# A change to a kernel

A Trainium2 kernel in raw Bass for eight cores. Each change is traced through the code before it is run; then its result is given, and at the end why.

## The inputs

From the reference program:

~~~python
kernel_name = 'mk_adj_preln_d1_adj_r2_ec2c25'
_drawn_inputs = setup_inputs
def setup_inputs(seed: int=0):
    np.random.seed(seed)
    _w = jnp.asarray
    def _rec_inputs():
        import jax
        import jax.numpy as jnp
        _gk = jax.random.key(seed)
        x = 7.22e-05 + 1 * jax.random.normal(jax.random.fold_in(_gk, 1), (32, 256, 1024), jnp.float32)
        _w = (1.0 + jnp.arange(256, dtype=jnp.float32)) ** (-0.5)
        _w = _w / _w.mean()
        _pij = jnp.clip(0.03125 * _w[:, None] * _w[None, :], 0.0, 1.0)
        _a = jax.random.uniform(jax.random.fold_in(_gk, 2), (256, 256)) < _pij
        _a = jnp.logical_or(_a, jnp.swapaxes(_a, -1, -2))
        _a = jnp.logical_or(_a, jnp.eye(256, dtype=bool))
        _af = _a.astype(jnp.float32)
        _af = _af * jax.random.uniform(jax.random.fold_in(_gk, 3), (256, 256), jnp.float32, 0.05, 0.0885215)
        adj = _af
        return (x, adj)
    x, adj = _rec_inputs()
    def _L0_gnn_setup():
        import jax, jax.numpy as jnp
        import numpy as np
        B, S, N = (8, 256, 1024)
        HID = 256
        K = 8
        def _construct_adj(x, k):
            Bn, Sn, Nn = x.shape
            fv = x.mean(axis=1)
            nf = fv / jnp.linalg.norm(fv, axis=1, keepdims=True)
            sim = nf[:, :, None] * nf[:, None, :]
            kk = min(k, Nn - 1)
            _, idx = jax.lax.top_k(sim, kk + 1)
            idx = idx[..., 1:]
            b_ix = jnp.arange(Bn)[:, None, None]
            r_ix = jnp.arange(Nn)[None, :, None]
            adj = jnp.zeros((Bn, Nn, Nn), x.dtype).at[b_ix, r_ix, idx].set(1.0)
            adj = jnp.maximum(adj, jnp.swapaxes(adj, 1, 2))
            d = jnp.arange(Nn)
            adj = adj.at[:, d, d].set(1.0)
            return adj
        def _gc(x, adj, W, b):
            deg = adj.sum(axis=2, keepdims=True)
            deg = jnp.where(deg == 0, jnp.ones_like(deg), deg)
            h = x @ W.T + b
            return jnp.einsum('bij,bjh->bih', adj / deg, h)
        key = jax.random.key(seed)
        k0, k1, k2 = jax.random.split(key, 3)
        x = jax.random.normal(k0, (B, S, N), jnp.float32)
        W1 = jax.random.normal(k1, (HID, S), jnp.float32) * 0.02
        b1 = jnp.zeros((HID,), jnp.float32)
        W2 = jax.random.normal(k2, (S, HID), jnp.float32) * 0.02
        b2 = jnp.zeros((S,), jnp.float32)
        return {'x': x, 'W1': W1, 'b1': b1, 'W2': W2, 'b2': b2}
    _L0_gnn_all = _L0_gnn_setup()
    _L0_gnn_in = {k: v for k, v in _L0_gnn_all.items() if k in ('b1', 'b2')}
    del _L0_gnn_all
    return {'x': x, 'adj': adj, 'L0_gnn_b1': _L0_gnn_in['b1'], 'L0_gnn_b2': _L0_gnn_in['b2']}
def setup_inputs(seed=0):
    import zlib
    import numpy as np
    out = dict(_drawn_inputs(seed))
    spreads = {'L0_gnn_b1': (0.0, 0.403), 'L0_gnn_b2': (0.0, 0.1)}
    factors = {}
    for name, (base, spread) in spreads.items():
        noise = np.random.default_rng([zlib.crc32(name.encode()), seed]).standard_normal(out[name].shape)
        drawn = base * np.exp(spread * noise) if base else spread * noise
        out[name] = jnp.asarray(drawn.astype(out[name].dtype))
    for name, factor in factors.items():
        out[name] = (out[name] * factor).astype(out[name].dtype)
    return out
~~~

## The kernel

This version passes the check below. Parts that the changes do not touch are left out, as marked.

~~~python
import concourse.bass as bass
from concourse import mybir
from contextlib import ExitStack
CORES = 8
def adjacency_gnn_kernel(nc, x, adj, b1, b2, out):
    F32 = mybir.dt.float32
    F16 = mybir.dt.float16
    U32 = mybir.dt.uint32
    I32 = mybir.dt.int32
    ALU = mybir.AluOpType
    ACT = mybir.ActivationFunctionType
    AX = mybir.AxisListType
    B, S, N = x.shape
    P = 128
    KT = S // P
    HALF = 512
    NH = N // HALF
    T = 8
    DEG = float(T + 1)
    HS = 1024.0
    EPS = 1e-5
    TINY = 2.0 ** -60
    RING = 3
    TILES = tuple((n, k) for n in range(B) for k in range(KT))
    TURN = {tile: t for t, tile in enumerate(TILES)}
    LAST = TILES[-1]
    NORM_ON_POOL = TILES[2:4]
    NORM_ON_DVE = tuple(tile for tile in TILES if tile not in NORM_ON_POOL)
    QUAD = 32
    NQ = P // QUAD
    QW = N // NQ
    FILLER = -2.0
    ctx = ExitStack()
    with ctx:
        def sb(name, shape, dt=F32):
            return ctx.enter_context(nc.sbuf_tensor(name, shape, dt))
        def sem(name):
            return ctx.enter_context(nc.semaphore(name))
        def sem_per_tile(name, first=0):
            return [[sem(f"{name}{n}_{k}") for k in range(KT)] if n >= first else None for n in range(B)]
        x_sb = sb("x_sb", [P, B, KT, N])
        h_f32 = sb("h_f32", [P, B, KT, N])
        h_split = sb("h_split", [P, B, 2, KT, N], F16)
        g_f32 = sb("g_f32", [P, B, KT, N])
        g_split = sb("g_split", [P, B, 2, KT, N], F16)
        result = h_f32
        adj_sb = sb("adj_sb", [P, KT, S])
        w_scaled = sb("w_scaled", [P, KT, S])
        w_raw = sb("w_raw", [P, KT, S])
        w_t32 = sb("w_t32", [P, KT, S])
# ... lines 51 to 56 stand in the diff
        rows_used = sb("rows_used", [P, 1])
        bound_row = sb("bound_row", [1, 4])
        eps_t = sb("eps_t", [P, 1])
        bias_rows = sb("bias_rows", [2 * KT, P])
        bias_t = sb("bias_t", [P, 2 * KT])
        b1_t, b2_t = bias_t[:, 0:KT], bias_t[:, KT:2 * KT]
        setup = sb("setup", [P, 8, KT])
        ROWMAX, CPOW, CINV, WSC, BABS, BND, BOUND, LARGEST = range(8)
        sc1 = sb("sc1", [P, KT, 2])
# ... lines 66 to 70 left out
        meanvar = sb("meanvar", [P, B, KT, 2])
        std = sb("std", [P, B, KT])
        nrm = sb("nrm", [P, B, 4, KT])
# ... lines 74 to 88 left out
        h_sum = sb("h_sum", [P, KT, B])
# ... lines 90 to 98 left out
        ps_ring = [ctx.enter_context(nc.psum_tensor(f"ps_ring{r}", [P, NH, HALF], F32)) for r in range(RING)]
        ps_cs = ctx.enter_context(nc.psum_tensor("ps_cs", [P, HALF], F32))
# ... lines 101 to 111 left out
        s_bound_max = sem("layer1_bound_of_all_rows")
        s_bound_all = sem("layer1_bound_on_all_partitions")
        s_large = sem("layer1_bound_copied")
        s_bias_rows = sem("biases_transposed")
        s_bias_t = sem("biases_copied")
        s_b1abs = sem("bias1_magnitude")
        s_cleared = sem("constants_cleared")
        s_ident = sem("identity_ready")
        s_ichain = sem("dve_identity_chain")
# ... lines 121 to 127 stand in the diff
        s_wscale = sem("w_scale_ready")
        s_scales = sem("scales_ready")
        s_wscaled = sem("w_scaled_ready")
        s_whi = sem("w_hi_ready")
        s_chain = sem("dve_chain")
        s_nchain = sem("dve_norm_chain")
        s_wchain = sem("dve_setup_chain")
        s_pchain = sem("pool_chain")
        s_var = sem("var_ready")
        s_std = sem("std_ready")
        s_norm = sem("norm_ready")
# ... lines 139 to 141 left out
        s_h = sem_per_tile("h_ready")
        s_hhi = sem_per_tile("h_hi_ready", 2)
        s_hlo = sem_per_tile("h_lo_ready", 2)
        s_cs = sem("colsum_done")
        s_csread = sem("colsum_read")
        s_csmax = sem("quarters_best_found")
        s_rank = sem("hubs_ranked")
        s_hubs = [sem(f"hub_products_gathered{n}") for n in range(B)]
        s_sums = sem("sums_through_layer1")
        s_hubsum = sem("hub_sum_ready")
        s_bias1 = [sem(f"bias1_ready{n}") for n in range(B)]
        s_q8 = sem("q8_ready")
        s_excess = [sem(f"hub_excess_ready{n}") for n in range(B)]
# ... lines 155 to 162 stand in the diff
        s_hubset = [sem(f"hub_columns_set{n}") for n in range(B)]
        s_gemm2 = sem("gemm2_done")
        s_xb = sem_per_tile("x_with_bias2_")
        s_o = sem_per_tile("out_ready")
        s_stored = sem("stored")
        s_flag = sem("flag_ready")
        s_flagrows = sem("flag_rows_ready")
        s_flagall = sem("flag_of_all_rows_ready")
# ... lines 171 to 180 left out
        any_x, any_h, any_g = x_sb[:, 0], x_sb[:, 1], x_sb[:, 2]
        any_y = x_sb[:, 3].rearrange("p k n -> p (k n)").rearrange("p (j s) -> p j s", j=NT)
        any_adj = h_f32[:, 0:4].rearrange("p a k n -> p (a k) n")
# ... lines 184 to 193 left out
        def any_bank(e):
            return ps_ring[e % BANKS // NH][:, e % NH, :]
# ... lines 196 to 206 left out
        PE_ORDER = (("warm_early", 8), ("warm", 10), ("weights_raw",), ("bias",), ("warm", 5),
# ... lines 208 to 216 left out
        UNITS = [(step[0].split("_")[0],) + step[1:] for step in PE_ORDER
                 if step[0] in ("gemm1_k0", "gemm2")]
        UNIT_OF = {step[:3]: step[3] for step in UNITS}
        GEMM1_ORDER = [step[1:3] for step in PE_ORDER if step[0] == "gemm1_k1"]
        GEMM2_ORDER = [step[1:3] for step in PE_ORDER if step[0] == "gemm2"]
        def unit(kind, n, m):
            return ps_ring[UNIT_OF[kind, n, m]]
# ... lines 224 to 229 left out
        def pieces_done(n, m):
            return sum(len(pieces(*tile)) for tile in GEMM2_ORDER[:GEMM2_ORDER.index((n, m))])
        SPARE = UNIT_OF["gemm2", B - 2, KT - 1]
        def in_colsum_bank(n, m, cols):
            return (n, m) == GEMM2_ORDER[0] and cols.start == 0
        def place(n, m, cols):
            if in_colsum_bank(n, m, cols):
                return ps_cs[:, cols]
            if cols.stop - cols.start < HALF and cols.stop == N:
                return ps_ring[SPARE][:, 0, 0:cols.stop - cols.start]
            start = cols.start % HALF
            return unit("gemm2", n, m)[:, cols.start // HALF, start:start + cols.stop - cols.start]
        PRODUCT1_F32 = (0, 1)
        HI_ON_ACT = (3,)
        PRODUCT2_F32 = (0,)
# ... lines 245 to 250 stand in the diff
            eng.wait_ge(s_rank, 1)
            regs = [eng.alloc_register(f"hub{n}_{t}") for t in range(T)]
            eng.load(regs, rank_idx[n:n + 1, 0:T])
            return [eng.snap(r, min_val=0, max_val=N - 1) for r in regs]
        def gather(eng, copy, columns, n):
            for m in range(KT):
                eng.wait_ge(s_aside[n][m], 1)
            for t, v in enumerate(columns):
                ins = copy(hub_p[:, n, :, t:t + 1], g_f32[:, n, :, bass.ds(v, 1)])
            ins.then_inc(s_hubs[n], 1)
        block = ctx.enter_context(nc.Block())
        @block.sync
        def _(sp):
            def load(n, k):
                sp.dma_start(x_sb[:, n, k, :], x[n, k * P:(k + 1) * P, :]).then_inc(x_in[n][k][0], 16)
            n, k = TILES[0]
            for hf in range(NH):
                cols = slice(hf * HALF, (hf + 1) * HALF)
                sp.dma_start(x_sb[:, n, k, cols], x[n, k * P:(k + 1) * P, cols]).then_inc(x_in[n][k][hf], 16)
            sp.dma_start(adj_sb[:, :, :], adj.rearrange("(m p) s -> p m s", p=P)).then_inc(in_adj, 16)
            for tile in TILES[1:]:
# ... lines 272 to 286 left out
                for k in range(KT):
                    sp.dma_start(any_x[:, k], x[n, k * P:(k + 1) * P, :]).then_inc(a_x, 16)
                sp.wait_ge(a_dve, ITEMS * n + ITEMS)
                for k in range(KT):
                    sp.dma_start(out[n, k * P:(k + 1) * P, :], any_out[:, k]).then_inc(a_stored, 16)
                sp.wait_ge(a_stored, 16 * KT * (n + 1))
            when_flagged(sp, any_sp, flag)
            sp.wait_ge(s_stored, 16 * stores)
        @block.gpsimd
# ... lines 296 to 306 stand in the diff
            pool.memset(best32[:, T * NQ:], FILLER).then_inc(s_fvset, 1)
            steps = [0]
            def link(ins):
# ... lines 310 to 315 stand in the diff
                pool.wait_ge(s_var, TURN[n, k] + 1)
                pool.wait_ge(s_inverse, NORM_ON_POOL.index((n, k)) + 1)
                link(pool.tensor_scalar(t1, meanvar[:, n, k, 1:2], EPS, y, ALU.add, ALU.mult))
                link(pool.tensor_scalar(t2, t1, y, -0.5 * HS ** -2, ALU.mult, ALU.mult))
                link(pool.tensor_scalar(scale, t2, 1.5, y, ALU.add, ALU.mult))
                pool.tensor_scalar(nmr[:, n, k:k + 1], meanvar[:, n, k, 0:1], scale, -1.0, ALU.mult, ALU.mult
                                   ).then_inc(s_norm_pool, 1)
            def w_split():
                pool.wait_ge(w_ready, 1)
# ... lines 325 to 328 left out
            def bound():
                pool.wait_ge(s_wscale, 1)
                pool.wait_ge(s_b1abs, 1)
                for m in range(KT):
                    ins = pool.tensor_scalar(setup[:, BND, m:m + 1], setup[:, ROWMAX, m:m + 1], 32.0 * S,
                                             setup[:, BABS, m:m + 1], ALU.mult, ALU.add)
# ... lines 335 to 337 left out
            def scales():
                pool.wait_ge(s_large, 1)
                large, inverse = setup[:, LARGEST, 0:1], setup[:, LARGEST, 1:2]
                pool.tensor_scalar(sc1[:, :, 0], setup[:, CPOW, :], inverse, 2.0 ** -2 / HS / DEG, ALU.mult, ALU.mult)
                pool.tensor_scalar(sc1[:, :, 1], setup[:, CPOW, :], inverse, T * 2.0 ** -2 / HS / N,
                                   ALU.mult, ALU.mult)
                pool.tensor_scalar(sc1_raw[:, :], inverse, 2.0 ** 11 / HS / DEG, None, ALU.mult)
                pool.tensor_scalar(sc2[:, :], setup[:, CPOW, :], large, 2.0 ** -24 / DEG, ALU.mult, ALU.mult)
                pool.wait_ge(s_bias_t, 1)
                pool.tensor_scalar(b1p[:, :], b1_t, inverse, 2.0 ** 11, ALU.mult, ALU.mult)
                pool.tensor_scalar(b1q[:, :], b1_t, inverse, T * 2.0 ** 11, ALU.mult, ALU.mult).then_inc(s_scales, 1)
            def h_high(n, k):
                pool.wait_ge(s_h[n][k], 1)
                pool.tensor_copy(h_split[:, n, 0, k], h_f32[:, n, k]).then_inc(s_hhi[n][k], 1)
            def h_low(n, k):
                pool.wait_ge(s_hhi[n][k], 1)
                pool.tensor_tensor(h_split[:, n, 1, k], h_f32[:, n, k], h_split[:, n, 0, k],
                                   ALU.subtract).then_inc(s_hlo[n][k], 1)
            def hub_values(n):
# ... lines 357 to 359 left out
                for m in range(KT):
                    pool.wait_ge(s_g[n][m], 1)
                    ins = pool.tensor_scalar(u2[:, n, m:m + 1], g_sum[:, n, m:m + 1], d_sum[:, n, m:m + 1],
                                             DEG / N, ALU.add, ALU.mult)
# ... lines 364 to 373 left out
            def set_hubs(n, columns):
                for m in range(KT):
                    pool.wait_ge(s_ghi[n][m], 1)
                    pool.wait_ge(s_glo[n][m], 1)
# ... lines 378 to 380 left out
                    ins = pool.tensor_copy(g_split[:, n, :, :, bass.ds(v, 1)], u_split[:, n])
                ins.then_inc(s_hubset[n], 1)
            def g_high(n, m):
                pool.wait_ge(s_q8, KT)
                pool.wait_ge(s_g[n][m], 1)
                pool.tensor_scalar(g_split[:, n, 0, m], g_f32[:, n, m], 1.0, q8[:, n, m:m + 1], ALU.mult, ALU.add
                                   ).then_inc(s_ghi[n][m], 1)
            def add_bias2(n, m):
                pool.wait_ge(s_bias_t, 1)
# ... lines 390 to 395 stand in the diff
                norm(*tile)
            add_bias2(0, 1)
            w_split()
            add_bias2(1, 0)
            scales()
            add_bias2(1, 1)
            for n in range(1, B):
                for k in range(KT):
                    if n in PRODUCT1_F32:
                        continue
                    if n not in HI_ON_ACT:
                        h_high(n, k)
                    h_low(n, k)
            hubs = [None, hub_registers(pool, 1)]
            gather(pool, pool.tensor_copy, hubs[1], 1)
# ... lines 411 to 418 stand in the diff
            hub_values(2)
            set_hubs(2, hubs[2])
            hub_values(3)
            set_hubs(3, hubs[3])
        @block.scalar
        def _(act):
            act.dma_start(bias_rows[0:KT, :], b1.rearrange("(m p) -> m p", p=P)).then_inc(in_small, 16)
            act.dma_start(bias_rows[KT:2 * KT, :], b2.rearrange("(m p) -> m p", p=P)).then_inc(in_small, 16)
# ... lines 427 to 429 left out
            def weights_scaled():
                act.wait_ge(s_wscale, 1)
                for m in range(KT):
                    nc.scalar.activation(w_scaled[:, m], adj_sb[:, m], ACT.Copy, scale=setup[:, WSC, m:m + 1]
                                         ).then_inc(s_wscaled, 1)
            def weights_back():
                act.wait_ge(w_transposed, 1)
                nc.scalar.activation(w_t32[:, :, :].rearrange("p k s -> p (k s)"), ps_ring[2][:, 1], ACT.Copy
                                     ).then_inc(w_ready, 1)
            def bound_copy():
                act.wait_ge(s_bound_all, 1)
                nc.scalar.activation(setup[:, LARGEST, :], ps_bound, ACT.Copy).then_inc(s_large, 1)
            def colsum_back():
                act.wait_ge(s_csmax, 1)
                for q in range(NQ):
                    nc.scalar.activation(fv[0:B, q * QW:(q + 1) * QW], ps_cs[QUAD * q:QUAD * q + B, 0:QW], ACT.Copy
                                         ).then_inc(s_csread, 1)
            def std_dev(n, k):
# ... lines 448 to 453 stand in the diff
                else:
                    act.wait_ge(s_norm, NORM_ON_DVE.index((n, k)) + 1)
                nc.scalar.activation(h_f32[:, n, k], x_sb[:, n, k], ACT.Relu,
                                     bias=nmr[:, n, k:k + 1], scale=rstd[:, n, k:k + 1],
                                     accum_out=h_sum[:, k, n:n + 1]).then_inc(s_h[n][k], 1)
            def h_high(n, k):
                act.wait_ge(s_h[n][k], 1)
                nc.scalar.activation(h_split[:, n, 0, k], h_f32[:, n, k], ACT.Copy).then_inc(s_hhi[n][k], 1)
            def add_bias2(n, m):
                act.wait_ge(s_bias_t, 1)
                act.wait_ge(s_h[n][m], 1)
                nc.scalar.activation(x_sb[:, n, m], x_sb[:, n, m], ACT.Identity, bias=b2_t[:, m:m + 1]
                                     ).then_inc(s_xb[n][m], 1)
            def set_aside(n, m):
                act.wait_ge(s_gemm1, GEMM1_ORDER.index((n, m)) + 1)
                nc.scalar.activation(g_f32[:, n, m], unit("gemm1", n, m)[:, :, :].rearrange("p a n -> p (a n)"),
                                     ACT.Copy).then_inc(s_aside[n][m], 1)
            def q_values():
                act.wait_ge(s_sums, 1)
                act.wait_ge(s_scales, 1)
                for m in range(KT):
                    nc.scalar.activation(q8[:, :, m], ps_sum[:, m, :], ACT.Relu, bias=b1q[:, m:m + 1],
                                         scale=sc1[:, m, 1:2]).then_inc(s_q8, 1)
            def g_tile(n, m):
                act.wait_ge(s_bias1[n], 1)
                act.wait_ge(s_aside[n][m], 1)
                nc.scalar.activation(g_f32[:, n, m], g_f32[:, n, m], ACT.Relu, bias=bq[:, n, m:m + 1],
                                     scale=product1_scale(n, m), accum_out=g_sum[:, n, m:m + 1]
                                     ).then_inc(s_g[n][m], 1)
            def set_hubs_f32(n, columns):
# ... lines 484 to 486 left out
                for v in columns[:HUBS_OF_ACT]:
                    ins = nc.scalar.activation(g_f32[:, n, :, bass.ds(v, 1)],
                                               u2[:, n].rearrange("p (m o) -> p m o", o=1), ACT.Copy)
                ins.then_inc(s_hubset[n], 1)
            def excess(n):
                act.wait_ge(s_bias1[n], 1)
                for m in range(KT):
                    nc.scalar.activation(gt[:, n, m], hub_p[:, n, m], ACT.Relu, bias=bq[:, n, m:m + 1],
                                         scale=product1_scale(n, m), accum_out=gt_sum[:, n, m:m + 1]
                                         ).then_inc(s_excess[n], 1)
            def g_high(n, m):
                act.wait_ge(s_q8, KT)
                act.wait_ge(s_g[n][m], 1)
# ... lines 500 to 506 stand in the diff
            std_dev(1, 0)
            weights_back()
            std_dev(1, 1)
            h_tile(1, 0)
            std_dev(2, 0)
            h_tile(1, 1)
            bound_copy()
            set_aside(0, 0)
            std_dev(2, 1)
            h_tile(2, 0)
            std_dev(3, 0)
            h_tile(2, 1)
            std_dev(3, 1)
            h_tile(3, 0)
            h_tile(3, 1)
# ... lines 522 to 527 left out
            gather(act, lambda dst, src: nc.scalar.activation(dst, src, ACT.Copy), hubs0, 0)
# ... lines 529 to 556 left out
            def any_act(n):
                act.wait_ge(a_var, n + 1)
                nc.scalar.activation(std[:, 0], meanvar[:, 0, :, 1], ACT.Sqrt, bias=eps_t[:, 0:1],
                                     scale=HS ** -2).then_inc(a_std, 1)
            when_flagged(act, any_act)
        @block.vector
        def _(dve):
            V = nc.vector
            class Chain:
# ... lines 566 to 571 left out
                def reach(self):
                    dve.wait_ge(self.done, self.n)
                def link(self, ins):
                    self.mark(ins)
                    self.reach()
            def st(j):
                return setup[:, j, :]
            c, cn, cw = Chain(s_chain), Chain(s_nchain), Chain(s_wchain)
            ci, cu = Chain(s_ichain), Chain(s_uchain)
            def identity():
                ci.link(V.memset(ramp[:, 0:1], 0.0))
# ... lines 583 to 589 stand in the diff
                    ins.then_inc(s_ident, 1)
                for q in range(NQ):
                    ins = V.memset(rows_used[QUAD * q:QUAD * q + B, :], 1.0)
                ins.then_inc(s_ident, 1)
            def bias_copy():
                dve.wait_ge(s_bias_rows, 1)
                V.tensor_copy(bias_t[:, :], ps_bias).then_inc(s_bias_t, 1)
# ... lines 597 to 605 stand in the diff
            def row_floor():
                cw.reach()
                cw.mark(V.tensor_scalar(st(ROWMAX), st(ROWMAX), TINY, None, ALU.max))
            def row_power():
                cw.reach()
                cw.mark(V.tensor_scalar(st(CPOW).bitcast(I32), st(ROWMAX).bitcast(I32), 0x7F800000, None,
                                        ALU.bitwise_and))
            def row_inverse():
                cw.reach()
                cw.mark(V.reciprocal(st(CINV), st(CPOW)))
            def row_scale():
                cw.reach()
                V.tensor_scalar(st(WSC), st(CINV), 2.0 ** 13, None, ALU.mult).then_inc(s_wscale, 1)
# ... lines 619 to 621 left out
            def bound_power():
                cw.reach()
                cw.mark(V.tensor_scalar(bound_row[:, 2:3].bitcast(I32), bound_row[:, 0:1].bitcast(I32),
                                       0x7F800000, None, ALU.bitwise_and))
            def bound_inverse():
                cw.reach()
                V.reciprocal(bound_row[:, 3:4], bound_row[:, 2:3]).then_inc(s_bound_max, 1)
            def bn_part(n, k, hf):
                if hf < len(x_in[n][k]):
                    dve.wait_ge(x_in[n][k][hf], 16)
                c.mark(V.bn_stats(stats[:, n, k, hf], x_sb[:, n, k, hf * HALF:(hf + 1) * HALF]))
            def bn_end(n, k):
                c.reach()
                V.bn_aggr(meanvar[:, n, k], stats[:, n, k].rearrange("p h s -> p (h s)")).then_inc(s_var, 1)
            def one(tile, n, k):
                return tile[:, n, k:k + 1]
            def inverse_std(n, k):
                dve.wait_ge(s_std, TURN[n, k] + 1)
                ins = V.reciprocal(nrm[:, n, 0, k:k + 1], one(std, n, k))
                if (n, k) in NORM_ON_POOL:
                    ins.then_inc(s_inverse, 1)
                else:
                    cn.mark(ins)
            def newton_a(n, k):
                dve.wait_ge(s_var, TURN[n, k] + 1)
                cn.reach()
                cn.mark(V.tensor_scalar(nrm[:, n, 1, k:k + 1], meanvar[:, n, k, 1:2], EPS, nrm[:, n, 0, k:k + 1],
                                        ALU.add, ALU.mult))
            def newton_b(n, k):
# ... lines 651 to 656 stand in the diff
                                        ALU.add, ALU.mult))
            def shift(n, k):
                cn.reach()
                V.tensor_scalar(one(nmr, n, k), meanvar[:, n, k, 0:1], one(rstd, n, k), -1.0,
                                ALU.mult, ALU.mult).then_inc(s_norm, 1)
            def norm(n, k):
                for step in (inverse_std, newton_a, newton_b, newton_c, shift):
                    step(n, k)
            def rank():
                rows = slice(0, B)
                last = QUAD * (NQ - 1) + B
                dve.wait_ge(s_cs, B)
                V.max(best_q[0:last, :], ps_cs[0:last, 0:QW]).then_inc(s_csmax, 1)
                dve.wait_ge(s_csmax, 1)
                dve.wait_ge(s_fvset, 3)
                for q in range(NQ):
                    c.mark(V.tensor_reduce(best32[rows, T * q:T * (q + 1)].rearrange("p (t o) -> p t o", o=1),
                                           best_q[QUAD * q:QUAD * q + B, :].rearrange("p (t o) -> p t o", o=1),
                                           AX.X, ALU.max))
                c.reach()
# ... lines 677 to 682 left out
            def doubts():
                rows = slice(0, B)
                last = QUAD * (NQ - 1) + B
                c.link(V.tensor_reduce(fv_min[0:last, :], ps_cs[0:last, 0:QW], AX.X, ALU.min))
# ... lines 687 to 695 left out
            def bias1(n):
                dve.wait_ge(s_scales, 1)
                dve.wait_ge(s_hubs[n], 1)
                V.tensor_reduce(hub_sum[:, n], hub_p[:, n], AX.X, ALU.add).then_inc(s_hubsum, 1)
                hub_sums[0] += 1
                dve.wait_ge(s_hubsum, hub_sums[0])
                for m in range(KT):
                    ins = V.tensor_scalar(bq[:, n, m:m + 1], hub_sum[:, n, m:m + 1], product1_scale(n, m), b1p[:, m:m + 1],
                                          ALU.mult, ALU.add)
                ins.then_inc(s_bias1[n], 1)
            hub_sums = [0]
            def set_aside(n, m):
                dve.wait_ge(s_gemm1, GEMM1_ORDER.index((n, m)) + 1)
                V.tensor_copy(g_f32[:, n, m], unit("gemm1", n, m)[:, :, :].rearrange("p a n -> p (a n)")
                              ).then_inc(s_aside[n][m], 1)
            def excess(n):
                dve.wait_ge(s_bias1[n], 1)
                for m in range(KT):
                    cu.mark(V.tensor_scalar(gt[:, n, m], hub_p[:, n, m], product1_scale(n, m), bq[:, n, m:m + 1],
                                            ALU.mult, ALU.add))
                cu.reach()
                cu.link(V.tensor_scalar(gt[:, n], gt[:, n], 0.0, None, ALU.max))
                V.tensor_reduce(gt_sum[:, n], gt[:, n], AX.X, ALU.add).then_inc(s_excess[n], KT)
# ... lines 719 to 722 left out
            def hub_value(n):
                cu.reach()
                for m in range(KT):
                    dve.wait_ge(s_g[n][m], 1)
                    ins = V.tensor_scalar(u2[:, n, m:m + 1], g_sum[:, n, m:m + 1], d_sum[:, n, m:m + 1],
                                          DEG / N, ALU.add, ALU.mult)
# ... lines 729 to 733 left out
                cu.reach()
# ... lines 735 to 737 left out
            def add_q(n, m):
                dve.wait_ge(s_q8, KT)
                dve.wait_ge(s_g[n][m], 1)
                V.tensor_scalar(g_f32[:, n, m], g_f32[:, n, m], q8[:, n, m:m + 1], None, ALU.add
                                ).then_inc(s_gq[m], 1)
            def g_low(n, m):
                dve.wait_ge(s_q8, KT)
                dve.wait_ge(s_ghi[n][m], 1)
                V.scalar_tensor_tensor(g_split[:, n, 1, m], g_f32[:, n, m], q8[:, n, m:m + 1],
                                       g_split[:, n, 0, m], ALU.add, ALU.subtract).then_inc(s_glo[n][m], 1)
            def output(n, m, wanted=None):
                dve.wait_ge(s_xb[n][m], 1)
                for z, cols in enumerate(pieces(n, m)):
                    if wanted is not None and z not in wanted:
                        continue
                    dve.wait_ge(s_gemm2, pieces_done(n, m) + z + 1)
                    V.scalar_tensor_tensor(result[:, n, m, cols], place(n, m, cols),
                                           sc2[:, m:m + 1], x_sb[:, n, m, cols], ALU.mult, ALU.add
                                           ).then_inc(s_o[n][m], 1)
            identity()
# ... lines 758 to 765 stand in the diff
            bn_part(0, 1, 1)
            row_power()
            bn_end(0, 1)
            row_inverse()
            bias_copy()
            row_scale()
            norm(0, 1)
            bn_part(1, 0, 0)
            bn_part(1, 0, 1)
            bn_end(1, 0)
            for tile, then in zip(TILES[2:], TILES[3:]):
                bn_part(*then, 0)
                inverse_std(*tile)
                if tile == TILES[3]:
                    bound_power()
                if tile not in NORM_ON_POOL:
                    newton_a(*tile)
                bn_part(*then, 1)
                if tile not in NORM_ON_POOL:
                    newton_b(*tile)
                if tile == TILES[3]:
# ... lines 787 to 791 left out
                if tile == TILES[2]:
                    bound_largest()
            norm(*LAST)
# ... lines 795 to 807 left out
            bias1(2)
            g_low(1, 0)
            hub_excess_of_mean(1)
            hub_value(1)
            g_low(1, 1)
            output(0, 0)
            output(0, 1, (0,))
            bias1(3)
            g_low(2, 0)
# ... lines 817 to 825 stand in the diff
            output(3, 0)
            output(3, 1)
            dve.wait_ge(s_chain, c.n)
            def any_dve(n):
                dve.wait_ge(a_x, 16 * KT * (n + 1))
                c.link(V.memset(any_ones, 1.0))
                c.link(V.tensor_scalar(setup[:, CINV], setup[:, CPOW], 2.0 ** -13, None, ALU.mult))
                for k in range(KT):
                    for hf in range(NH):
                        c.link(V.bn_stats(stats[:, 0, k, hf], any_x[:, k, hf * HALF:(hf + 1) * HALF]))
                    c.link(V.bn_aggr(meanvar[:, 0, k], stats[:, 0, k].rearrange("p h s -> p (h s)")))
                V.tensor_scalar(nrm[:, 0, 1], meanvar[:, 0, :, 1], EPS, HS ** -2, ALU.add, ALU.mult
# ... lines 838 to 840 left out
                y, v, t1, t2 = (nrm[:, 0, z] for z in range(4))
                c.link(V.reciprocal(y, std[:, 0]))
                c.link(V.scalar_tensor_tensor(t1, y, -0.5, v, ALU.mult, ALU.mult))
                c.link(V.tensor_tensor(t2, t1, y, ALU.mult))
                c.link(V.scalar_tensor_tensor(t1, t2, 1.5, y, ALU.add, ALU.mult))
                c.link(V.tensor_scalar(rstd[:, 0], t1, 1.0 / HS, None, ALU.mult))
                c.link(V.scalar_tensor_tensor(nmr[:, 0], meanvar[:, 0, :, 0], -1.0, rstd[:, 0], ALU.mult, ALU.mult))
                for k in range(KT):
                    c.link(V.tensor_scalar(any_h[:, k], any_x[:, k], rstd[:, 0, k:k + 1], nmr[:, 0, k:k + 1],
                                           ALU.mult, ALU.add))
# ... lines 851 to 858 left out
                for hf in range(NH):
                    filled(IT_SUM + hf)
                    read(V.tensor_scalar(half(any_sum, hf), any_bank(IT_SUM + hf)[0:1, :], 0.0, None, ALU.add))
# ... lines 862 to 869 left out
                c.link(V.tensor_scalar(row_some, row_zero, -1.0, 1.0, ALU.mult, ALU.add))
                c.link(V.memset(row_tie, 0.0))
                V.memset(row_tie[:, 1:1 + T], 1.0).then_inc(a_rows, 1)
                for j in range(NT):
                    filled(IT_Y1 + j)
                    read(V.tensor_copy(any_y[:, j], any_bank(IT_Y1 + j)[:, 0:S]))
# ... lines 876 to 890 left out
                for u in range(UN):
# ... lines 892 to 894 left out
                    c.link(V.tensor_tensor(dst, any_bank(IT_G + u), half(any_rdeg, hf), ALU.mult))
                    c.link(V.tensor_scalar(dst, dst, setup[:, CINV, m:m + 1], b1_t[:, m:m + 1], ALU.mult, ALU.add))
                    read(V.tensor_scalar(dst, dst, 0.0, None, ALU.max))
                for j in range(NT):
                    filled(IT_Y2 + j)
                    read(V.tensor_copy(any_y[:, j], any_bank(IT_Y2 + j)[:, 0:S]))
                for u in range(UN):
# ... lines 902 to 904 left out
                    c.link(V.tensor_tensor(dst, any_bank(IT_OUT + u), half(any_rdeg, hf), ALU.mult))
                    c.link(V.tensor_scalar(dst, dst, setup[:, CINV, m:m + 1], b2_t[:, m:m + 1], ALU.mult, ALU.add))
                    read(V.tensor_tensor(dst, dst, half(any_x[:, m], hf), ALU.add))
                dve.wait_ge(s_chain, c.n)
            when_flagged(dve, any_dve)
        @block.tensor
        def _(pe):
            MM = nc.tensor.matmul
            pe.wait_ge(consts, 3)
            def weights_raw():
                pe.wait_ge(in_adj, 16)
                for k in range(KT):
                    for m in range(KT):
                        at = (k * KT + m) * P
                        ins = nc.tensor.transpose(ps_ring[2][:, 1, at:at + P], adj_sb[:, m, k * P:(k + 1) * P],
                                                  ident[:, :])
# ... lines 921 to 927 stand in the diff
                        ins = nc.tensor.transpose(ps_ring[2][:, 1, at:at + P], w_scaled[:, m, k * P:(k + 1) * P],
                                                  ident[:, :])
                ins.then_inc(w_transposed, 1)
            def colsum(n, first=0, end=KT):
# ... lines 932 to 938 stand in the diff
                    ins.then_inc(s_cs, 1)
            TERMS = ((0, 0), (1, 0), (0, 1))
            def unit_free(kind, n, m):
                at = UNITS.index((kind, n, m, UNIT_OF[kind, n, m]))
                last = [step for step in UNITS[:at] if step[3] == UNIT_OF[kind, n, m]]
                if last:
                    before, bn, bm, _ = last[-1]
                    if before == "gemm1":
                        pe.wait_ge(s_aside[bn][bm], 1)
                    else:
                        pe.wait_ge(s_o[bn][bm], NH)
            def gemm1(n, m, k):
# ... lines 951 to 957 stand in the diff
                    products = [(w_t32[:, k], h_f32[:, n, k], s_h[n][k])]
                else:
                    pe.wait_ge(w_ready, 1 + KT)
                    products = [(w_t[:, w, k], h_split[:, n, l, k], (s_hhi, s_hlo)[l][n][k]) for w, l in TERMS]
                for z, (w, src, ready) in enumerate(products):
                    pe.wait_ge(ready, 1)
                    for hf in range(NH):
                        ins = MM(unit("gemm1", n, m)[:, hf], w[:, m * P:(m + 1) * P],
# ... lines 966 to 969 left out
            def gemm1_k0(n, m):
                gemm1(n, m, 0)
            def gemm1_k1(n, m):
                gemm1(n, m, 1)
            def gemm2(n, m):
# ... lines 975 to 979 left out
                for cols in pieces(n, m):
# ... lines 981 to 988 left out
                    for z, (w, src) in enumerate(terms):
                        ins = MM(place(n, m, cols), w[:, m * P:(m + 1) * P], src[:, cols],
# ... lines 991 to 995 left out
            def bound_to_all():
                pe.wait_ge(s_bound_max, 1)
                MM(ps_bound, ones[:, :], bound_row[:, 2:4], start=True, stop=True).then_inc(s_bound_all, 1)
            def bias():
                pe.wait_ge(in_small, 32)
                nc.tensor.transpose(ps_bias, bias_rows[:, :], ident[0:2 * KT, 0:2 * KT]).then_inc(s_bias_rows, 1)
            def sums():
                pe.wait_ge(s_large, 1)
                for m in range(KT):
                    for k in range(KT):
                        ins = MM(ps_sum[:, m, :], w_t32[:, k, m * P:(m + 1) * P], h_sum[:, k, :],
                                 start=k == 0, stop=k == KT - 1)
                ins.then_inc(s_sums, 1)
            def flag():
                pe.wait_ge(s_flagrows, NQ + 2)
                pe.wait_ge(s_q8, KT)
                last = QUAD * (NQ - 1) + B
                MM(ps_flag, rows_used[0:last, :], flags[0:last, :], start=True, stop=True).then_inc(s_flagall, 1)
            def warm_early(count):
                for _ in range(count):
                    MM(ps_ring[2][0:64, 0, 0:64], onehot[:, :], onehot[:, :], start=True, stop=True)
            def warm(count):
                pe.wait_ge(s_ident, NQ + 1)
                for _ in range(count):
                    MM(ps_ring[2][:, 0, 0:P], ident[:, :], ident[:, :], start=True, stop=True)
            for step in PE_ORDER:
                {"colsum": colsum, "gemm1_k0": gemm1_k0, "gemm1_k1": gemm1_k1, "gemm2": gemm2, "sums": sums,
                 "warm": warm, "warm_early": warm_early, "weights": weights, "weights_raw": weights_raw, "bias": bias,
                 "bound_row": bound_row_of_all, "bound_all": bound_to_all, "flag": flag}[step[0]](*(step[1:] if step[0] == "colsum" else step[1:3]))
            def any_pe(n):
                def item(e, pairs, rows=P, cols=HALF):
# ... lines 1027 to 1030 left out
                    for z, (lhs, rhs) in enumerate(pairs):
                        ins = MM(any_bank(e)[0:rows, 0:cols], lhs, rhs, start=z == 0, stop=z == len(pairs) - 1)
# ... lines 1033 to 1035 left out
                def products(e, src):
                    for j in range(NT):
                        item(e + j, [(src[:, k, j * P:(j + 1) * P], any_w[:, k, :]) for k in range(KT)], cols=S)
# ... lines 1039 to 1080 left out
~~~

## The check

Each version is built for the chip and then run in the instruction-level simulator with its race detector on. The run must end, and the outputs must be finite and agree with the reference within bounds. A version can fail by a data race, a semaphore race, a deadlock, NaN or inf, wrong values, a read of memory that it has not written, or a refusal by the build. The simulator fills memory that was never written with NaN and refuses most reads of bytes that still belong to an earlier tile.

## Change 1, to the kernel above

~~~diff
--- before.py
+++ after.py
@@ -51,6 +51,9 @@
         w_t = sb("w_t", [P, 2, KT, S], F16)
         ident = sb("ident", [P, P])
         onehot = sb("onehot", [P, 2 * 32])
+        scalehot = sb("scalehot", [P, 2 * 32])
+        minus_mean = sb("minus_mean", [P, 1])
+        centred_sum = sb("centred_sum", [P, 1])
         ramp = sb("ramp", [P, QUAD])
         ramp_t = sb("ramp_t", [P, QUAD])
         ones = sb("ones", [1, P])
@@ -121,7 +124,8 @@
         w_transposed = sem("w_transposed")
         w_ready = sem("w_ready")
         w_raw_transposed = sem("w_raw_transposed")
-        w_raw_ready = sem("w_raw_ready")
+        w_raw_ready = [sem(f"w_raw_ready{k}") for k in range(KT)]
+        s_centre = sem("minus_mean_ready")
         x_in = [[[sem(f"x_in{n}_{k}_{hf}") for hf in range(NH if (n, k) == TILES[0] else 1)] for k in range(KT)]
                 for n in range(B)]
         s_fvset = sem("ranking_buffers_set")
@@ -155,8 +159,8 @@
         s_gemm1 = sem("gemm1_done")
         s_aside = sem_per_tile("product1_set_aside")
         s_g = sem_per_tile("g_ready")
-        s_ghi = sem_per_tile("g_hi_ready")
-        s_glo = sem_per_tile("g_lo_ready")
+        s_ghi = sem_per_tile("g_hi_ready", 1)
+        s_glo = sem_per_tile("g_lo_ready", 1)
         s_gq = [sem(f"g_with_q_ready{k}") for k in range(KT)]
         s_u = [sem(f"hub_value_ready{n}") for n in range(B)]
         s_uchain = sem("dve_hub_value_chain")
@@ -245,6 +249,8 @@
         HUB_VALUE_ON_DVE = (0, 1)
         HUBS_OF_ACT = 4
         PRODUCT1_RAW = (0,)
+        CENTRED = TILES[0]
+        first_scale = scalehot[:, QUAD:QUAD + 1]
         def product1_scale(n, m):
             return sc1_raw[:, 0:1] if n in PRODUCT1_RAW else sc1[:, m, 0:1]
         def hub_registers(eng, n):
@@ -296,11 +302,12 @@
         def _(pool):
             pool.memset(ident[:, :], 0.0).then_inc(s_cleared, 1)
             pool.memset(onehot[:, :], 0.0).then_inc(s_cleared, 1)
+            pool.memset(scalehot[:, :], 0.0).then_inc(s_cleared, 1)
             pool.memset(eps_t[:, :], EPS * HS ** -2).then_inc(consts, 1)
             pool.memset(ones[:, :], 1.0).then_inc(consts, 1)
             pool.memset(rows_used[:, :], 0.0).then_inc(s_cleared, 1)
             pool.memset(flags[:, :], 0.0).then_inc(s_cleared, 1)
-            pool.wait_ge(s_cleared, 4)
+            pool.wait_ge(s_cleared, 5)
             pool.memset(onehot[:, 32:33], 1.0).then_inc(consts, 1)
             pool.memset(best1[:, :], FILLER).then_inc(s_fvset, 1)
             pool.memset(fv[:, N:N + 8], FILLER).then_inc(s_fvset, 1)
@@ -310,6 +317,11 @@
                 steps[0] += 1
                 ins.then_inc(s_pchain, 1)
                 pool.wait_ge(s_pchain, steps[0])
+            def centred_total():
+                n, k = CENTRED
+                pool.wait_ge(s_norm, 1)
+                pool.wait_ge(s_h[n][k], 1)
+                link(pool.tensor_scalar(h_sum[:, k, n:n + 1], centred_sum[:, :], first_scale, None, ALU.mult))
             def norm(n, k):
                 y, t1, t2 = (nrm[:, n, z, k:k + 1] for z in range(3))
                 scale = rstd[:, n, k:k + 1]
@@ -390,6 +402,7 @@
                 pool.wait_ge(s_h[n][m], 1)
                 pool.tensor_scalar(x_sb[:, n, m], x_sb[:, n, m], 1.0, b2_t[:, m:m + 1], ALU.mult, ALU.add
                                    ).then_inc(s_xb[n][m], 1)
+            centred_total()
             bound()
             add_bias2(0, 0)
             for tile in NORM_ON_POOL:
@@ -411,8 +424,8 @@
             hubs[0] = hub_registers(pool, 0)
             hubs += [hub_registers(pool, 2)]
             set_hubs_f32(0, hubs[0])
+            gather(pool, pool.tensor_copy, hubs[2], 2)
             g_high(1, 0)
-            gather(pool, pool.tensor_copy, hubs[2], 2)
             hubs += [hub_registers(pool, 3)]
             gather(pool, pool.tensor_copy, hubs[3], 3)
             set_hubs(1, hubs[1])
@@ -448,6 +461,14 @@
                 act.wait_ge(s_var, TURN[n, k] + 1)
                 nc.scalar.activation(std[:, n, k:k + 1], meanvar[:, n, k, 1:2], ACT.Sqrt, bias=eps_t[:, 0:1],
                                      scale=HS ** -2).then_inc(s_std, 1)
+            def h_centred(n, k):
+                act.wait_ge(s_centre, 1)
+                nc.scalar.activation(h_f32[:, n, k], x_sb[:, n, k], ACT.Relu, bias=minus_mean[:, 0:1], scale=1.0,
+                                     accum_out=centred_sum[:, 0:1]).then_inc(s_h[n][k], 1)
+            def weights_raw_back(k):
+                act.wait_ge(w_raw_transposed, 1)
+                nc.scalar.activation(w_raw[:, k], ps_ring[2][:, 1, k * S:(k + 1) * S], ACT.Copy
+                                     ).then_inc(w_raw_ready[k], 1)
             def h_tile(n, k):
                 if (n, k) in NORM_ON_POOL:
                     act.wait_ge(s_norm_pool, NORM_ON_POOL.index((n, k)) + 1)
@@ -500,7 +521,8 @@
                 nc.scalar.activation(g_split[:, n, 0, m], g_f32[:, n, m], ACT.Identity,
                                      bias=q8[:, n, m:m + 1]).then_inc(s_ghi[n][m], 1)
             std_dev(0, 0)
-            h_tile(0, 0)
+            h_centred(0, 0)
+            weights_raw_back(1)
             std_dev(0, 1)
             weights_scaled()
             h_tile(0, 1)
@@ -583,7 +605,7 @@
                 for w in (1, 2, 4, 8, 16):
                     ci.link(V.tensor_scalar(ramp[:, w:2 * w], ramp[:, 0:w], float(w), None, ALU.add))
                 ci.link(V.transpose(ramp_t[:, :], ramp[:, :]))
-                dve.wait_ge(s_cleared, 4)
+                dve.wait_ge(s_cleared, 5)
                 for q in range(NQ):
                     rows = slice(QUAD * q, QUAD * (q + 1))
                     ins = V.tensor_tensor(ident[rows, rows], ramp[rows, :], ramp_t[rows, :], ALU.is_equal)
@@ -597,9 +619,11 @@
                 V.tensor_reduce(st(BABS).rearrange("p (m o) -> p m o", o=1),
                                 ps_bias[:, 0:KT].rearrange("p (m o) -> p m o", o=1), AX.X, ALU.max,
                                 apply_absolute_value=True).then_inc(s_b1abs, 1)
-            def weights_raw_back():
+            def weights_raw_back(k):
                 dve.wait_ge(w_raw_transposed, 1)
-                V.tensor_copy(w_raw[:, :, :].rearrange("p k s -> p (k s)"), ps_ring[2][:, 1]).then_inc(w_raw_ready, 1)
+                dve.wait_ge(s_norm, 1)
+                V.tensor_scalar(w_raw[:, k], ps_ring[2][:, 1, k * S:(k + 1) * S], first_scale, None, ALU.mult
+                                ).then_inc(w_raw_ready[k], 1)
             def row_max():
                 dve.wait_ge(in_adj, 16)
                 cw.mark(V.tensor_reduce(st(ROWMAX), adj_sb[:, :, :], AX.X, ALU.max, apply_absolute_value=True))
@@ -651,6 +675,14 @@
                 cn.reach()
                 cn.mark(V.tensor_scalar(nrm[:, n, 2, k:k + 1], nrm[:, n, 1, k:k + 1], nrm[:, n, 0, k:k + 1],
                                         -0.5 * HS ** -2, ALU.mult, ALU.mult))
+            def centre(n, k):
+                dve.wait_ge(s_var, TURN[n, k] + 1)
+                V.tensor_scalar(minus_mean[:, 0:1], meanvar[:, n, k, 0:1], -1.0, None, ALU.mult).then_inc(s_centre, 1)
+            def newton_c_centred(n, k):
+                cn.reach()
+                dve.wait_ge(s_cleared, 5)
+                ins = V.tensor_scalar(first_scale, nrm[:, n, 2, k:k + 1], 1.5, nrm[:, n, 0, k:k + 1], ALU.add, ALU.mult)
+                ins.then_inc(s_norm, 1)
             def newton_c(n, k):
                 cn.reach()
                 cn.mark(V.tensor_scalar(one(rstd, n, k), nrm[:, n, 2, k:k + 1], 1.5, nrm[:, n, 0, k:k + 1],
@@ -758,8 +790,12 @@
             for hf in range(NH):
                 bn_part(0, 0, hf)
             bn_end(0, 0)
-            norm(0, 0)
-            weights_raw_back()
+            centre(0, 0)
+            inverse_std(0, 0)
+            newton_a(0, 0)
+            newton_b(0, 0)
+            newton_c_centred(0, 0)
+            weights_raw_back(0)
             row_max()
             bn_part(0, 1, 0)
             row_floor()
@@ -817,9 +853,10 @@
             g_low(2, 1)
             output(0, 1, (1,))
             output(1, 0)
+            output(1, 1, (0,))
             g_low(3, 0)
             g_low(3, 1)
-            output(1, 1)
+            output(1, 1, (1,))
             output(2, 0)
             flag_out()
             output(2, 1)
@@ -921,7 +958,8 @@
                 ins.then_inc(w_raw_transposed, 1)
             def weights():
                 pe.wait_ge(s_wscaled, KT)
-                pe.wait_ge(w_raw_ready, 1)
+                for ready in w_raw_ready:
+                    pe.wait_ge(ready, 1)
                 for k in range(KT):
                     for m in range(KT):
                         at = (k * KT + m) * P
@@ -932,7 +970,8 @@
                 for k in range(first, end):
                     pe.wait_ge(s_h[n][k], 1)
                     for q in range(NQ):
-                        ins = MM(ps_cs[QUAD * q:QUAD * (q + 1), 0:QW], onehot[:, QUAD - n:2 * QUAD - n],
+                        hot = scalehot if (n, k) == CENTRED else onehot
+                        ins = MM(ps_cs[QUAD * q:QUAD * (q + 1), 0:QW], hot[:, QUAD - n:2 * QUAD - n],
                                  h_f32[:, n, k, q * QW:(q + 1) * QW],
                                  start=(n == 0 and k == 0), stop=(n == B - 1 and k == KT - 1))
                 if end == KT:
@@ -951,7 +990,7 @@
                 if k == 0:
                     unit_free("gemm1", n, m)
                 if n in PRODUCT1_RAW:
-                    pe.wait_ge(w_raw_ready, 1)
+                    pe.wait_ge(w_raw_ready[k], 1)
                     products = [(w_raw[:, k], h_f32[:, n, k], s_h[n][k])]
                 elif n in PRODUCT1_F32:
                     pe.wait_ge(w_ready, 1)
~~~

### Trace

1. The hunks in order:
   - Buffers: adds `scalehot` [P,64], `minus_mean` and `centred_sum`, both [P,1].
   - Semaphores: `w_raw_ready` becomes one per k, `s_centre` is added, and `s_ghi`/`s_glo` start at batch 1.
   - Constants: `CENTRED` is tile (0,0), and `first_scale` is `scalehot` column 32.
   - Pool: one more memset with `s_cleared` 5, a new `centred_total`, and `gather(…, 2)` moved ahead of `g_high(1, 0)`.
   - ScalarE: `h_centred(0,0)` replaces `h_tile(0,0)`, followed by `weights_raw_back(1)`.
   - VectorE: waits on `s_cleared` 5, `weights_raw_back(0)` scales its half, and `centre` and `newton_c_centred` replace `norm(0,0)`. Output (1,1) is split by piece.
   - TensorE: `weights` waits for both halves, `colsum` uses `scalehot` for (0,0), and the raw gemm1 waits per k.

2. Arithmetic. Is the factored normalisation equal to the old one? The old form was Relu(x·r − mean·r). The new one is Relu(x − mean), with r applied later. `std` is sqrt((var+EPS)·HS^-2), so `nrm[...,0]` is HS/sigma and the Newton result is positive. r·Relu(z) equals Relu(r·z) for r > 0. This closes.

3. Users of the unscaled `h_f32[:,0,0]`.
   - gemm1 uses `w_raw[:, 0]`. The transpose writes at `at = (k*KT+m)*P`, so k=0 fills columns 0..255 and k=1 fills 256..511. These match `k * S:(k + 1) * S` with S=256.
   - The partition after the transpose is the source row of block k=0, the same row that owns `first_scale[p]`. Scaling by partition is right.
   - `w_raw` is used only for batch 0 in the printed gemm1. `PRODUCT1_RAW` is (0,), and k=1 has a normally scaled h and a plain copy.

4. Column sum. For n=0, `hot[:, QUAD - n:2 * QUAD - n]` is columns 32..63, whose first column is `first_scale`. The others are zero from the memset. For (0,1) it is `onehot`. The values are right if the column is written in time.

5. `h_sum[:,0,0]`: `centred_total` waits for `s_norm` 1 and `s_h[0][0]`, then links its write on `s_pchain`. It runs before `bound()`, and `sums` waits for `s_large`, which follows from the bound. `s_large` also needs the VectorE and TensorE bound steps, but those follow the Pool's bound according to the names; the lines between are left out. No earlier reader of this column is printed.

6. Counts. `newton_c_centred` gives `s_norm` its first increment, and `shift(0,1)` the second. `h_tile(0,1)` waits for index 1 + 1 = 2. `rstd` and `nmr` of (0,0) are no longer written, and their printed reader `h_tile(0,0)` is gone. `s_cleared` gets ident, onehot, scalehot, rows_used and flags, which is 5, and all printed waits say 5. `first_scale` is written after that wait, so the memset and the column write are ordered. The fallback path writes its own `rstd`.

7. Gather move. Does `gather(2)` before `g_high(1,0)` close a cycle? Previously gathers 2 and 3 both preceded `set_hubs(1)`, so `gemm2` of batch 1 could not be needed by them. VectorE runs `bias1(2)`, which needs `s_hubs[2]`, before `g_low(1,0)`, which needs `s_ghi[1][0]`. The new Pool order serves them in that order. No cycle appears in the printed lines.

8. Output split. `output(1,1,(0,))` waits for `pieces_done(1,1)+0+1`. That product does not need the batch 3 low part. The remaining piece follows with its own count. It closes, apart from `pieces`, which is left out.

9. `scalehot` against `colsum(0,0)`. TensorE waits only for `s_h[0][0]`, which now comes from `h_centred`. That waits for `s_centre`, incremented before `inverse_std`, the Newton steps and the write of `first_scale`. Does anything else put the column write before the matmul? A preceding `weights` or raw gemm1 would, through `w_raw_ready[0]`. The printed head of `PE_ORDER` is warm-up, `weights_raw`, `bias`, warm-up; the rest is left out. `colsum` takes `first` and `end`, so k=0 can be issued apart. This stays a possible data race that the printed lines cannot settle.

10. Readback of the raw transposes. ScalarE reads `ps_ring[2][:, 1, 256:512]` after `act.wait_ge(w_raw_transposed, 1)`, behind `h_centred`. VectorE reads `ps_ring[2][:, 1, 0:256]` after `w_raw_transposed` and `s_norm` 1. HALF is 512 fp32, 2 KiB, so both halves are one bank on all 128 partitions. Is there an edge between the two reads? `h_centred` depends on `centre`, not on `newton_c_centred`. ScalarE's following instruction does not wait for `w_raw_ready[0]`, and VectorE's does not wait for `w_raw_ready[1]` or `s_h`. Neither read is ordered against the other.

11. Does it matter that both are reads? The Trainium skill's PSUM page says ScalarE and VectorE on one bank and quadrant at once raise `PSUM_COLLISION`, reads against reads included, even on disjoint columns, with wrong data for the readers. The kernel itself orders such a pair elsewhere: `colsum_back` waits for `s_csmax`, though its copy needs no maximum. The timing is close: after `s_centre`, ScalarE takes one 1024-element activation, about 1 µs, and VectorE takes four [P,1] instructions before a 256-element read. Overlap is plausible and nothing forbids it.

12. Later writers of that bank. `weights` loops over both `w_raw_ready` semaphores before its transposes overwrite the bank, so TensorE is ordered against both readers.

13. Weighing. The arithmetic, the counts and the queue moves hold. The unordered ScalarE and VectorE reads of one PSUM bank are present on every schedule, and whether they meet in time depends on timing. The possibly unordered `first_scale` read by the column-sum matmul points to the same class. The forecast is a data race, with a bank conflict as its form, tempered by the fact that both bank accesses are reads and the order of `colsum` is left out.

Verdict before the run: it fails with a data race (chance of passing: 42 in 100).

### Result

The version failed with a data race.

~~~text
PsumBankConflict: PSUM bank conflict (core 0): DVE READ(ps_ring2) and the earlier Activation READ(ps_ring2) both use PSUM bank 5, partitions 0-31, and nothing orders them: the earlier instruction is Activation instruction #6 and engine DVE is only synchronized with Activation instructions through #4.
Prior Instruction I-687 : ACT Activation wait:S[w_raw_transposed]>=1 out=[dt.float32@w_raw_set+256:[[512, 128], [1, 256]]] in=[dt.float32@ps_ring2_set+768:[[1024, 128], [1, 256]], 0, 1, 0] func=ActivationFunctionType.Copy  update:S[w_raw_ready1]++1
Current Instruction I-931 : DVE TensorScalarPtr wait:S[norm_ready]>=1 out=[dt.float32@w_raw_set:[[512, 128], [1, 256]]] in=[dt.float32@ps_ring2_set+512:[[1024, 128], [1, 256]], dt.float32@scalehot_set+32:[[64, 128], [1, 1]]] op0=AluOpType.mult reverse0=False op1=AluOpType.bypass reverse1=False apply_transpose=False is_tensor_scalar_addr=False is_scalar_tensor_tensor=False is_tensor_tensor_scan=False negate_second_output=False  update:S[w_raw_ready0]++1
~~~

## Trying a fix

Steps 10 and 11 found it: the Activation copy of `ps_ring2` from element 768 and the DVE scaling read from 512 share bank 5. DVE knows Activation only through #4, the copy is #6. One edge between them would repair it. The possibly unordered `first_scale` read of step 9 gets one too.

~~~diff
--- before.py
+++ after.py
@@ -468,4 +468,5 @@
             def weights_raw_back(k):
                 act.wait_ge(w_raw_transposed, 1)
+                act.wait_ge(w_raw_ready[0], 1)
                 nc.scalar.activation(w_raw[:, k], ps_ring[2][:, 1, k * S:(k + 1) * S], ACT.Copy
                                      ).then_inc(w_raw_ready[k], 1)
@@ -970,4 +971,6 @@
                 for k in range(first, end):
                     pe.wait_ge(s_h[n][k], 1)
+                    if (n, k) == CENTRED:
+                        pe.wait_ge(s_norm, 1)
                     for q in range(NQ):
                         hot = scalehot if (n, k) == CENTRED else onehot
~~~

The ScalarE copy now starts after VectorE has read its half, and the column sum after `first_scale` is written. From ScalarE, VectorE's path to `w_raw_ready[0]` needs only `std_dev(0, 0)`, which is issued earlier; its other waits, that for the raw transposes among them, do not depend on ScalarE's copy, so no cycle is visible. `s_norm` grows only on VectorE, after a wait on its first count. The remaining risk is a second fault in the moved gather, the split output or left-out lines. Chance of passing: 83 in 100.

The patched version passed the check.

The run confirms that one wait from ScalarE's copy to VectorE's read cures the bank conflict; the patched version was not run on a chip. ScalarE's copy, and what it issues behind it, gives up its overlap with VectorE's half. The mirror edge, VectorE waiting for `w_raw_ready[1]`, would also serve. The `s_norm` wait in `colsum` was tested by no run alone; its need was guessed from the left-out rest of `PE_ORDER`.

## Why change 1 failed

The rule that decides is the one on the skill's PSUM page: two engines must not use one bank and quadrant unordered, reads and disjoint columns included. Before the change a single VectorE copy read the raw transposes out of this bank. ScalarE's read of the same bank in `weights_back` waits for `w_transposed`, which TensorE raises only after its wait for that copy, so the two were ordered.

A chip would be harmed if the reads overlap, as the page gives it: error status 1004 and wrong data. Whether these two overlap in time on a chip was not measured.

The trace in hindsight. The forecast was right, and steps 10 and 11 decided it.

Steps 5, 8 and 9 rested on left-out lines. The patched version keeps the moved gather and the split output, and both passed. It orders the column-sum matmul of tile (0,0) after `s_norm`, so its run does not tell whether the access of step 9 was already ordered.

To carry over. When one engine's readback of a PSUM bank is split between ScalarE and VectorE, check that semaphore waits, direct or through another engine, order the two reads, or that the reads use separate banks or separate quadrants; disjoint columns and mere reading do not excuse the pair.
